# A change to a kernel

A Trainium2 kernel in raw Bass. Each change is traced through the code before it is run; then its result is given, and at the end why.

## The inputs

From the reference program:

~~~python
kernel_name = 'mk_conv_attn_hybrid_d2_conv_nchw256_r2_608108'
~~~

The reference program's inputs, by name, type and shape:

~~~text
x: float32 [8, 128, 32, 32]
L0_conv_wq: float32 [16, 128]
L0_conv_bq: float32 [16]
L0_conv_wk: float32 [16, 128]
L0_conv_bk: float32 [16]
L0_conv_wv: float32 [128, 128]
L0_conv_bv: float32 [128]
L1_attn_g_in_w: float32 [384, 128]
L1_attn_g_in_b: float32 [384]
L1_attn_g_out_w: float32 [128, 128]
L1_attn_g_out_b: float32 [128]
L1_attn_t_in_w: float32 [384, 128]
L1_attn_t_in_b: float32 [384]
L1_attn_t_out_w: float32 [128, 128]
L1_attn_t_out_b: float32 [128]
L1_attn_fus_w1: float32 [256, 256]
L1_attn_fus_b1: float32 [256]
L1_attn_fus_w2: float32 [128, 256]
L1_attn_fus_b2: float32 [128]
L1_attn_ffn_w1: float32 [256, 128]
L1_attn_ffn_b1: float32 [256]
L1_attn_ffn_w2: float32 [128, 256]
L1_attn_ffn_b2: float32 [128]
L1_attn_gn_g: float32 [128]
L1_attn_gn_b: float32 [128]
L1_attn_fn_g: float32 [128]
L1_attn_fn_b: float32 [128]
L1_ffn_gate_w: float32 [128, 8]
L1_ffn_gate_b: float32 [8]
L1_ffn_w1: float32 [8, 128, 512]
L1_ffn_b1: float32 [8, 512]
L1_ffn_w2: float32 [8, 512, 128]
L1_ffn_b2: float32 [8, 128]
~~~

## The kernel

This version passes the check below. Parts that the changes do not touch are left out, as marked.

~~~python
from contextlib import ExitStack
import numpy as np
import concourse.bass as bass
from concourse import mybir
F32 = mybir.dt.float32
BF16 = mybir.dt.bfloat16
U32 = mybir.dt.uint32
ALU = mybir.AluOpType
ACT = mybir.ActivationFunctionType
AX = mybir.AxisListType
P = 128
B = 8
N = 1024
C = 128
NT = N // P
HT = NT // 2
HN = N // 2
D = 16
HEADS = C // D
QH = 4
# ... lines 21 to 30 left out
KROWS = TERMS * D
KM = KROWS + 3
GROUPS = 2 * NT
TILES = GROUPS * QH
E = 8
# ... lines 36 to 39 left out
ROW = C + 4
# ... lines 41 to 46 left out
NORM_STEPS = HT + 3
# ... lines 48 to 50 left out
HEAD_USES = (
    [("x_tokens", h) for h in range(2)] + [("conv_qk", h) for h in range(2)]
    + [("conv_v", h) for h in range(2)] + [("conv_max", t) for t in range(2 * NT)] + [("conv_guard",)]
    + [u for h in range(2) for u in
# ... lines 55 to 61 stand in the diff
HEAD_TURNS = [(len(HEAD_USES) + 1) // 2, len(HEAD_USES) // 2]
TAIL_USES = (
    [("o_tokens", q, h) for q in range(QUADS) for h in range(2)]
    + [("o_channels", w, h) for w in range(2) for h in range(2)]
    + [("fuse1", m, h) for h in range(2) for m in range(2)] + [("fuse2", h) for h in range(2)]
    + [("x1_channels", h) for h in range(2)]
    + [("ffn1", m, h) for h in range(2) for m in range(2)] + [("ffn2", h) for h in range(2)]
    + [("n2_channels", h) for h in range(2)] + [("logits",), ("ranks",)]
# ... lines 70 to 96 stand in the diff
    for n in range(TILES):
        while has_next and done < TILES and n >= 8 and done < (n - 8) * TILES / 48:
            s.append((ahead, ("max_tile", next_quad, done)))
            done += 1
        s.append((0, ("score_tile", quad, n)))
        if n % QH == QH - 1 and n >= QH:
            s.append((0, ("pv_group", quad, n // QH - 1)))
            if n // QH - 1 == NT - 1:
                s.append((0, ("o_copy", quad, 0)))
    if has_next:
# ... lines 107 to 143 stand in the diff
    x_b = x.rearrange("b c h w -> b c (h w)")
    out_b = out.rearrange("b c h w -> b c (h w)")
    parts_d = nc.dram_tensor("parts_d", [B, 3, 3, C, N], BF16).ap()
# ... lines 147 to 152 stand in the diff
    with ctx:
        def sb(name, shape, dt=F32):
            return ctx.enter_context(nc.sbuf_tensor(name, shape, dt))
        def sem(name):
            return ctx.enter_context(nc.semaphore(name))
        bank = [ctx.enter_context(nc.psum_tensor(f"bank{i}", [P, HN], F32)) for i in range(8)]
# ... lines 159 to 162 left out
        tail_ps = bank[7]
# ... lines 164 to 172 left out
        gT = sb("gT", [P, 3, C])
# ... lines 174 to 194 left out
        t_tok = sb("t_tok", [P, NT, C])
        a_tok = sb("a_tok", [P, NT, C])
        a_cm = sb("a_cm", [P, N])
# ... lines 198 to 226 left out
        t_old = sb("t_old", [P, NT, C])
        a_old = sb("a_old", [P, NT, C])
# ... lines 229 to 232 left out
        x1 = sb("x1", [P, NT, C])
        stats2 = sb("stats2", [P, HT, 6])
        mv2 = sb("mv2", [P, HT, 3])
        rstd2 = sb("rstd2", [P, HT])
        rows = sb("rows", [P, NT, ROW])
# ... lines 238 to 269 left out
        weights_filled = sem("weights_filled")
# ... lines 271 to 277 stand in the diff
        split_out = sem("split_out")
# ... lines 279 to 285 left out
        a_made = sem("a_made")
# ... lines 287 to 303 left out
        tail_full = sem("tail_full")
        tail_free = sem("tail_free")
        hid_made = sem("hid_made")
        bias_added = sem("bias_added")
        norm2_step = sem("norm2_step")
        norm2_rstd = sem("norm2_rstd")
        u_normed = sem("u_normed")
# ... lines 311 to 313 left out
        t2_made = sem("t2_made")
        t2_out = sem("t2_out")
        n2_made = sem("n2_made")
# ... lines 317 to 341 left out
        def after(eng, s, count):
            if not isinstance(count, int) or count > 0:
                eng.wait_ge(s, count)
        def head_fill(pe, b, use):
            k = HEAD_BANK[use]
            after(pe, head_free[k], b * HEAD_TURNS[k] + HEAD_TURN[use])
            return head_ps[k], head_full[k]
        def head_read(eng, b, use):
            k = HEAD_BANK[use]
            after(eng, head_full[k], b * HEAD_TURNS[k] + HEAD_TURN[use] + 1)
            return head_ps[k], head_free[k]
        def head_done(eng, b, *uses):
            for use in uses:
                k = HEAD_BANK[use]
                after(eng, head_free[k], b * HEAD_TURNS[k] + HEAD_TURN[use] + 1)
# ... lines 357 to 363 stand in the diff
            def take(order, i):
                for ahead, (name, *args) in order:
# ... lines 366 to 375 stand in the diff
        NAT = [("cqk", None, 2 * D), ("cv", wv, P)]
# ... lines 377 to 400 left out
        def _(sp):
# ... lines 402 to 425 left out
            for dst, src in loads:
                sp.dma_start(dst, src).then_inc(weights_in, 16)
# ... lines 428 to 431 left out
            for e in range(E * CT // NT):
                sp.dma_start(rows_d[e * NT * P:(e + 1) * NT * P, :].rearrange("(t p) r -> p t r", p=P),
                             rows[:, :, :]).then_inc(scratch_zeroed, 16)
            def load_x(b):
                if not (isinstance(b, int) and b == 0):
# ... lines 437 to 448 stand in the diff
                sp.dma_start(parts_d[b, w].rearrange("s c n -> c s n")[0:rows_], parts[0:rows_, :, :])\
                  .then_inc(split_out, 16)
            def conv_stacks(b):
                if not (isinstance(b, int) and b == 0):
                    head_done(sp, b - 1, ("conv_exp", 1, NT - 2), ("conv_exp", 1, NT - 1))
                after(sp, split_out, b * 48 + 16)
                for r in range(TERMS):
                    sp.dma_start(cq_stack[D * r:D * r + D, :], parts_d[b, 0, Q_PART[r], 0:D, :])\
                      .then_inc(cstacks_in, 16)
                    sp.dma_start(ck_stack[D * r:D * r + D, :], parts_d[b, 0, K_PART[r], D:2 * D, :])\
                      .then_inc(cstacks_in, 16)
            def conv_guard(b):
                head_done(sp, b, ("conv_guard",))
                for s in range(3):
                    dst = cq_stack[KROWS + s:KROWS + s + 1, :].rearrange("a (t p) -> a t p", p=P)
                    sp.dma_start(dst, cneg_rows[s * NT:s * NT + NT, :]).then_inc(cguard_in, 16)
            def local_qkv(b, i):
# ... lines 466 to 469 left out
            def global_stacks(b, quad):
# ... lines 471 to 474 left out
                for r in range(TERMS):
                    for w, st, part in ((1, q_stack[quad], Q_PART[r]), (2, k_stack[quad], K_PART[r])):
                        src = parts_d[b, w, part].rearrange("(h d) n -> d h n", d=D)
                        sp.dma_start(st[D * r:D * r + D, :, :], src[:, quad * QH:(quad + 1) * QH, :])\
                          .then_inc(gstacks_in[quad], 16)
            def guard(b, quad):
                after(sp, max_free, b * 2 * (TILES + 1) + (quad + 1) * (TILES + 1))
# ... lines 482 to 488 stand in the diff
                    after(sp, out_, (b + 1) * HT * 32)
                after(sp, scratch_zeroed, SCRATCH_LOADS * 16)
                win = bass.AP(kv_d, (b * (N + 2 * PAD) + 2 * g * P) * 2 * C,
                              [[2 * C, P], [P * 2 * C, 2], [1, WIN * 2 * C]])
                sp.dma_start(kv_win[:, :, :, :].rearrange("p i w c -> p i (w c)"), win).then_inc(kv_in, 16)
                sp.dma_start(ql_tok[:, :, :],
                             ql_d[b, 2 * g * P:(2 * g + 2) * P, :].rearrange("(i p) c -> p i c", p=P))\
                  .then_inc(kv_in, 16)
            def norm_t2(b, h):
                if h == 1:
# ... lines 499 to 507 stand in the diff
                sp.wait_ge(ext_full, e * 3)
# ... lines 509 to 528 left out
        def _(pool):
# ... lines 530 to 567 left out
            pool.memset(stats[:, 0, 0:1], 0.0).then_inc(consts_made, 1)
# ... lines 569 to 581 stand in the diff
                for i in range(2):
# ... lines 583 to 588 stand in the diff
                        lprod[:, i, :, :].rearrange("p w (h d) -> p w h d", d=LD),
# ... lines 590 to 602 stand in the diff
                after(pool, affine_step, b * 6 + h * 1 + 1)
                pool.tensor_tensor(x1[:, t, :], x1[:, t, :], wide(BC["gn_b"]), ALU.add).then_inc(x1_made, 1)
                after(pool, x1_made, b * 2 + h + 1)
# ... lines 606 to 612 stand in the diff
                after(pool, affine_step, b * 6 + 2 + 2 * h + 1)
# ... lines 614 to 621 stand in the diff
                for i in range(NT):
# ... lines 623 to 630 stand in the diff
                    if i * P % HN == 0:
                        pool.wait_ge(t2_out, B * 16)
                        pool.wait_ge(ey_made[c], nth)
                    pool.indirect_dma_start(t2_d, bass.IndirectOffsetOnAxis(ap=token_e[:, i:i + 1], axis=0),
                                            y_e[:, i, :], None, bounds_check=last_token, oob_is_err=False,
                                            compute_op=ALU.add).then_inc(ey_out, 16)
        @block.tensor
        def _(pe):
            mm = nc.tensor.matmul
# ... lines 640 to 691 left out
            def conv_pv(b, i):
# ... lines 693 to 697 left out
                for j in range(NT):
                    last = mm(ps[:, 0:C + 1], cprob[:, j, (i % HT) * P:(i % HT + 1) * P], cv_tok[:, j, :],
                              start=(j == 0), stop=(j == NT - 1))
                last.then_inc(full, 1)
            def a_channels(b, h):
                ps, full = head_fill(pe, b, ("a_channels", h))
                after(pe, a_made, b * 2 + h + 1)
                for i in range(HT):
                    last = turn(ps[:, i * P:(i + 1) * P], a_tok[:, HT * h + i, :])
                last.then_inc(full, 1)
            def global_qk(b, w, h):
                ps, full = head_fill(pe, b, ("global_qk", w, h))
                head_done(pe, b, ("a_channels", h))
                mm(ps[:, :], gT[:, w, :], a_cm[:, h * HN:(h + 1) * HN], start=True, stop=True).then_inc(full, 1)
            def local_qkv(b, i):
# ... lines 713 to 723 stand in the diff
            def max_tile(b, quad, n):
# ... lines 725 to 730 left out
            def guard(b, quad):
# ... lines 732 to 735 left out
            def score_tile(b, quad, n):
# ... lines 737 to 742 left out
                half, j = g // NT, g % NT
                mm(score_ps[n % 2][:, :], k_stack[quad][0:KM, h, j * P:(j + 1) * P],
                   q_stack[quad][0:KM, h, half * HN:(half + 1) * HN], start=True, stop=True).then_inc(score_full, 1)
            def pv_group(b, quad, g):
                half, j = g // NT, g % NT
                after(pe, exp_made, b * 2 * TILES + quad * TILES + g * QH + QH)
# ... lines 749 to 755 stand in the diff
                last.then_inc(pv_made, 1)
            def o_tokens(b, quad, h):
                tail_fill_at(b, ("o_tokens", quad, h))
                after(pe, o_copied, b * 4 + quad * 2 + h + 1)
                for i in range(HT):
                    last = turn(tail_ps[:, i * P:(i + 1) * P], o_raw[:, quad, h, i * P:(i + 1) * P])
                last.then_inc(tail_full, 1)
            def tail_fill_at(b, use):
                after(pe, tail_free, tail_count(b, use))
            def o_channels(b, w, h):
                tail_fill_at(b, ("o_channels", w, h))
                if w == 1 and h == 0:
                    after(pe, ol_made, (b + 1) * 4)
                for i in range(HT):
                    t = HT * h + i
                    src = og_tok[:, t, :, :, :].rearrange("p q h d -> p (q h d)") if w == 0 else ol_tok[:, t, :]
                    last = turn(tail_ps[:, i * P:(i + 1) * P], src)
                last.then_inc(tail_full, 1)
            def fuse1(b, m, h):
                tail_fill_at(b, ("fuse1", m, h))
                for k, w in enumerate((fgT, flT)):
                    last = mm(tail_ps[:, :], w[:, m * C:(m + 1) * C], y_cm[:, k, h * HN:(h + 1) * HN],
                              start=(k == 0), stop=(k == 1))
                last.then_inc(tail_full, 1)
# ... lines 780 to 808 left out
            def logits(b):
                tail_fill_at(b, ("logits",))
                for i in range(NT):
                    last = mm(tail_ps[:, i * E:(i + 1) * E], y_cm[:, 1, i * P:(i + 1) * P], gate[:, :],
                              start=True, stop=True)
                last.then_inc(tail_full, 1)
            def ranks(b):
# ... lines 816 to 819 left out
                mm(tail_ps[:, NT * E:2 * NT * E], ones[:, :], oh, start=True, stop=True).then_inc(tail_full, 1)
            walk(pe, dict(x_tokens=x_tokens, conv_qk=conv_qk, conv_v=conv_v, conv_max=conv_max,
                          conv_guard=conv_guard, conv_exp=conv_exp, conv_pv=conv_pv, a_channels=a_channels,
                          global_qk=global_qk, local_qkv=local_qkv, global_v=global_v, max_tile=max_tile,
# ... lines 824 to 830 stand in the diff
                    if c != 1:
                        pe.wait_ge(ext_free, e * 3 + c // 2)
                    for i in range(n // P):
                        last = turn(bank[c % 2][:, i * P:(i + 1) * P], rows_e[:, lo // P + i, 0:C])
                    last.then_inc(ext_full, 1)
# ... lines 836 to 849 left out
                for c, (lo, n) in enumerate(XT_CHUNKS):
# ... lines 851 to 854 left out
                    for i in range(n // P):
                        for f in range(FC):
                            last = mm(bank[6 + c % 2][:, i * C:(i + 1) * C], hid_e[f][:, lo + i * P:lo + (i + 1) * P],
# ... lines 858 to 860 left out
            with pe.Fori(0, B) as b:
                for k in range(2):
                    pe.wait_ge(fin_in[k], b * 16 + 16)
                    pe.wait_ge(fin_made[k], b)
                    for i in range(HT):
                        last = turn(bank[k][:, i * P:(i + 1) * P], fin_tok[k][:, i, :])
                    last.then_inc(fin_full[k], 1)
        @block.scalar
        def _(act):
            def to(dst, src, **kw):
                return nc.scalar.activation(dst, src, ACT.Identity if kw else ACT.Copy, **kw)
            act.wait_ge(weights_used, len(NAT) + 5)
# ... lines 873 to 879 stand in the diff
                ps, free = head_read(act, b, use)
# ... lines 881 to 884 left out
                to(split_x[0:rows_, n], ps[0:rows_, :], bias=bias, scale=scale)\
                    .then_inc(free, 1)
            def conv_qk(b, h):
                split_load(b, ("conv_qk", h), 0, h, 2 * D, cols[0:2 * D, COL["conv"]:COL["conv"] + 1], 1.0)
            def global_qk(b, w, h):
# ... lines 890 to 893 left out
            def conv_guard(b):
                ps, free = head_read(act, b, ("conv_guard",))
                after(act, cguard_in, b * 48)
                to(cneg_rows[:, :], ps[:, :].bitcast(BF16)[0:3 * NT, 0:P]).then_inc(free, 1)
            def conv_exp(b, h, j):
                ps, free = head_read(act, b, ("conv_exp", h, j))
# ... lines 900 to 903 left out
                nc.scalar.activation(cprob[:, j, :], ps[:, :], ACT.Exp).then_inc(free, 1)
# ... lines 905 to 911 stand in the diff
                g, h = n // QH, n % QH
                if h == 0 and not (isinstance(b, int) and b == 0 and quad == 0 and g < 2):
                    after(act, pv_made, b * 2 * GROUPS + quad * GROUPS + g - 1)
                nc.scalar.activation(prob[:, g % 2, h, :], score_ps[n % 2][:, :], ACT.Exp).then_inc(exp_made, 1)
            def o_copy(b, quad, h):
                after(act, pv_made, b * 2 * GROUPS + quad * GROUPS + (h + 1) * NT)
# ... lines 918 to 924 stand in the diff
            def tail_wait(b, use):
                after(act, tail_full, tail_count(b, use) + 1)
            def o_channels(b, w, h):
                tail_wait(b, ("o_channels", w, h))
                to(y_cm[:, w, h * HN:(h + 1) * HN], tail_ps[:, :]).then_inc(tail_free, 1)
            def silu(b, use, count, bias):
                tail_wait(b, use)
# ... lines 932 to 934 left out
                to(half_t[:, :], tail_ps[:, :], bias=bias, scale=0.5).then_inc(tail_free, 1)
            def fuse1(b, m, h):
                silu(b, ("fuse1", m, h), 2 * h + m, hcols[:, 1 + m:2 + m])
            def ffn1(b, m, h):
                silu(b, ("ffn1", m, h), 4 + 2 * h + m, hcols[:, 3 + m:4 + m])
            def x1_channels(b, h):
                tail_wait(b, ("x1_channels", h))
                to(y_cm[:, 0, h * HN:(h + 1) * HN], tail_ps[:, :]).then_inc(tail_free, 1)
            def n2_channels(b, h):
                tail_wait(b, ("n2_channels", h))
                to(y_cm[:, 1, h * HN:(h + 1) * HN], tail_ps[:, :]).then_inc(tail_free, 1)
            def ranks(b):
                after(act, route_step, b * ROUTE_STEPS + 2)
# ... lines 948 to 954 stand in the diff
                to(b1_e[:, :], b1c[:, bass.ds(e * FC, FC)]).then_inc(eb1_made, 1)
                for c, (lo, n) in enumerate(XT_CHUNKS):
# ... lines 957 to 975 left out
        def _(dve):
# ... lines 977 to 1037 left out
            def statistics(src, st, mv_, step, n):
                for i in range(HT):
                    v.bn_stats(st[:, i, :], src[:, i, :]).then_inc(step, 1)
                after(dve, step, n + HT)
                v.tensor_tensor(mv_[:, :, 0], st[:, :, 1], st[:, :, 4], ALU.add)
                v.tensor_tensor(mv_[:, :, 2], st[:, :, 1], st[:, :, 4], ALU.subtract)
                v.tensor_tensor(mv_[:, :, 1], st[:, :, 2], st[:, :, 5], ALU.add).then_inc(step, 1)
                after(dve, step, n + HT + 1)
                v.tensor_scalar(mv_[:, :, 0], mv_[:, :, 0], 0.5, None, ALU.mult)
                v.tensor_scalar(mv_[:, :, 1], mv_[:, :, 1], 1.0 / C, EPS, ALU.mult, ALU.add)
                v.tensor_tensor(mv_[:, :, 2], mv_[:, :, 2], mv_[:, :, 2], ALU.mult).then_inc(step, 1)
                after(dve, step, n + HT + 2)
                v.scalar_tensor_tensor(mv_[:, :, 1], mv_[:, :, 2], 0.25, mv_[:, :, 1], ALU.mult, ALU.add)\
                    .then_inc(step, 1)
            def normalise(dst, src, mv_, rstd_):
                for i in range(HT):
# ... lines 1054 to 1067 stand in the diff
                ps, free = head_read(dve, b, ("local_qkv", i))
                if not (isinstance(b, int) and b == 0 and i < 2):
                    after(dve, lqkv_out[i % 2], b * HT * 32 + i // 2 * 32)
                v.tensor_tensor(lqkv[:, i % 2, :], ps[:, 0:3 * C],
# ... lines 1072 to 1084 stand in the diff
                v.tensor_reduce(gmax[:, h, i, j:j + 1], max_ps[max_bank(quad, n)][:, :], AX.X, ALU.max)\
                    .then_inc(max_free, 1)
            def guard(b, quad):
# ... lines 1088 to 1098 left out
            def tail_wait(b, use):
                after(dve, tail_full, tail_count(b, use) + 1)
            def o_tokens(b, quad, h):
                tail_wait(b, ("o_tokens", quad, h))
                ps = tail_ps[:, :].rearrange("p (t h c) -> p t h c", h=QH, c=CG)
                n = b * 4 + quad * 2 + h
                v.reciprocal(grecip[:, :, :], ps[:, :, :, D]).then_inc(grecip_made, 1)
                after(dve, grecip_made, n + 1)
# ... lines 1107 to 1113 stand in the diff
                                lprod[:, :, :, :].rearrange("p i w (h d) -> p (i w h) d", d=LD), AX.X, ALU.add)\
                    .then_inc(local_step, 1)
                after(dve, local_step, n + 1)
                v.tensor_tensor(ls[:, :, :, :], ls[:, :, :, :], lmask[:, 2 * g:2 * g + 2, :, :], ALU.add)\
                    .then_inc(local_step, 1)
                after(dve, local_step, n + 2)
                v.tensor_reduce(lmx[:, :, :], ls[:, :, :, :].rearrange("p i w h -> p i h w"), AX.X, ALU.max)\
                    .then_inc(local_step, 1)
# ... lines 1122 to 1127 stand in the diff
                after(dve, local_step, n + 5)
                v.reciprocal(lsum[:, :, :], lsum[:, :, :]).then_inc(local_step, 1)
# ... lines 1130 to 1135 stand in the diff
                v.tensor_reduce(ol_tok[:, 2 * g:2 * g + 2, :],
                                lprod[:, :, :, :].rearrange("p i w c -> p i c w"), AX.X, ALU.add).then_inc(ol_made, 1)
            def silu(b, use, m, h):
                tail_done(dve, b, use)
                v.scalar_tensor_tensor(hid[:, m, h * HN:(h + 1) * HN], tanh_t[:, :], 1.0, half_t[:, :],
                                       ALU.add, ALU.mult).then_inc(hid_made, 1)
            def fuse1(b, m, h):
                silu(b, ("fuse1", m, h), m, h)
            def ffn1(b, m, h):
                silu(b, ("ffn1", m, h), m, h)
            def residual(b, use, h):
                tail_wait(b, use)
                t = slice(HT * h, HT * h + HT)
                v.tensor_tensor(x1[:, t, :], tail_ps[:, :].rearrange("p (t c) -> p t c", c=C), a_old[:, t, :],
                                ALU.add).then_inc(tail_free, 1)
            def fuse2(b, h):
# ... lines 1152 to 1154 left out
                residual(b, ("fuse2", h), h)
            def ffn2(b, h):
                after(dve, x1_bias, b * 2 + h + 1)
# ... lines 1158 to 1188 stand in the diff
                k = [0]
# ... lines 1190 to 1193 left out
                v.tensor_tensor(lg[:, :, :], tail_ps[:, 0:NT * E].rearrange("p (t e) -> p t e", e=E),
                                gate_bc[:, None, :].to_broadcast([P, NT, E]), ALU.add)\
                    .then_inc(tail_free, 1)
# ... lines 1197 to 1206 left out
            def ranks(b):
# ... lines 1208 to 1218 left out
                tail_wait(b, ("ranks",))
# ... lines 1220 to 1224 left out
                v.tensor_copy(cum[:, 0, :], cum[:, NT, :]).then_inc(tail_free, 1)
                step(v.tensor_tensor(cand[:, :, :], cand[:, :, :], onehot[:, :, :], ALU.mult))
                step(v.tensor_reduce(rank[:, :], cand[:, :, :], AX.X, ALU.add))
                step(v.tensor_scalar(over[:, :], rank[:, :], float(CAP), STEP_UP, ALU.is_gt, ALU.mult))
                step(v.scalar_tensor_tensor(rank[:, :], idx[:, :], float(CAP), rank[:, :], ALU.mult, ALU.add))
# ... lines 1230 to 1238 stand in the diff
                dve.wait_ge(ey_out, e * CT * 16)
# ... lines 1240 to 1243 left out
                for c, (lo, n) in enumerate(XT_CHUNKS):
# ... lines 1245 to 1247 left out
                    v.tensor_tensor(y, bank[6 + c % 2][:, 0:n].rearrange("p (t c) -> p t c", c=C),
                                    b2_e[:, 0:1, :].to_broadcast([P, nt, C]), ALU.add).then_inc(ey_free, 1)
# ... lines 1250 to 1273 left out
def kernel(**inputs):
# ... lines 1275 to 1280 left out
    for name in _INS:
        a = _np.ascontiguousarray(inputs[name])
        arrays[f"in_{name}_dram"] = a
        args.append(nc.dram_tensor(f"in_{name}_dram", a.shape, _mybir.dt.from_np(a.dtype), kind="ExternalInput").ap())
    for i, (shape, dtype) in enumerate(_OUTS):
        dt = _mybir.dt.from_np(_np.dtype(dtype))
        args.append(nc.dram_tensor(f"out_{i}_dram", shape, dt, kind="ExternalOutput").ap())
# ... lines 1288 to 1290 left out
~~~

## The check

Each version is built for the chip and then run in the instruction-level simulator with its race detector on. The run must end, and the outputs must be finite and agree with the reference within bounds. A version can fail by a data race, a semaphore race, a deadlock, NaN or inf, wrong values, a read of memory that it has not written, or a refusal by the build. The simulator fills memory that was never written with NaN and refuses most reads of bytes that still belong to an earlier tile.

## Change 1, to the kernel above

~~~diff
--- before.py
+++ after.py
@@ -55,7 +55,7 @@
        [("conv_exp", h, j) for j in range(NT)] + [("conv_pv", i) for i in range(HT * h, HT * h + HT)]]
     + [("a_channels", h) for h in range(2)]
     + [("global_qk", w, h) for w in range(2) for h in range(2)]
-    + [("local_qkv", i) for i in range(NT)] + [("global_v", h) for h in range(2)]
+    + [("local_qkv", i) for i in range(NT)]
 )
 HEAD_BANK = {u: n % 2 for n, u in enumerate(HEAD_USES)}
 HEAD_TURN = {u: n // 2 for n, u in enumerate(HEAD_USES)}
@@ -70,27 +70,38 @@
 )
 TAIL_TURN = {u: n for n, u in enumerate(TAIL_USES)}
 TAIL_TURNS = len(TAIL_USES)
-def head_steps():
-    s = [("load_x",), ("hand_over",), ("x_tokens", 0), ("x_tokens", 1), ("conv_qk", 0), ("conv_qk", 1)]
-    s += [("split", 0), ("conv_stacks",), ("conv_v", 0), ("conv_v", 1)]
-    s += [("conv_max", t) for t in range(2 * NT)] + [("conv_guard",)]
+def head_a_steps():
+    s = [("x_tokens", 0), ("x_tokens", 1), ("conv_qk", 0), ("conv_qk", 1), ("split", 0), ("conv_stacks",)]
+    s += [("conv_v", 0), ("conv_v", 1), 20]
+    return s + [("conv_max", t) for t in range(2 * NT)] + [3, ("conv_guard",)]
+def head_b_steps():
+    s = []
     for h in range(2):
-        s += [("conv_exp", h, j) for j in range(NT)]
+        s += [("conv_exp", h, j) for j in range(NT)] + [1]
         s += [("conv_pv", i) for i in range(HT * h, HT * h + HT)]
-    s += [("norm_t", 0), ("norm_t", 1), ("a_channels", 0), ("a_channels", 1)]
+        s += [("stats_t", h), 2, ("norm_t", h)]
+    s += [("keep",), 3, ("a_channels", 0), ("a_channels", 1), 2]
     for w in range(2):
         s += [("global_qk", w, 0), ("global_qk", w, 1), ("split", 1 + w)]
-    s += [("local_qkv", i) for i in range(NT)]
+        s += [("local_qkv", i) for i in range(HT * w, HT * w + HT)]
     return s
-def tail_steps():
+def local_steps():
+    s = []
+    for g in range(NT // 2):
+        s += [("local_dot", g), 5, ("local_max", g), 1, ("local_sum", g), 5, ("local_out", g)]
+    return s
+def tail_a_steps():
     s = [("o_tokens", q, h) for q in range(QUADS) for h in range(2)]
-    s += [("o_channels", w, h) for w in range(2) for h in range(2)]
-    s += [("fuse1", m, h) for h in range(2) for m in range(2)] + [("fuse2", 0), ("fuse2", 1)]
-    s += [("norm_u", 0), ("norm_u", 1), ("x1_channels", 0), ("x1_channels", 1)]
-    s += [("ffn1", m, h) for h in range(2) for m in range(2)] + [("ffn2", 0), ("ffn2", 1)]
-    s += [("norm_v", 0), ("norm_v", 1), ("norm_t2", 0), ("norm_t2", 1), ("n2_channels", 0), ("n2_channels", 1)]
-    s += [("logits",), ("ranks",), ("route",)]
-    return s
+    return s + [("o_channels", w, h) for w in range(2) for h in range(2)]
+def tail_b_steps():
+    s = [("recall",)]
+    s += [("fuse1", m, h) for h in range(2) for m in range(2)] + [1, ("fuse2", 0), ("fuse2", 1)]
+    s += [("stats_u", 0), 2, ("norm_u", 0), ("stats_u", 1), 2, ("norm_u", 1), 6]
+    s += [("x1_channels", 0), 4, ("x1_channels", 1)]
+    s += [("ffn1", m, h) for h in range(2) for m in range(2)] + [1, ("ffn2", 0), ("ffn2", 1)]
+    s += [("stats_v", 0), 2, ("norm_v", 0), ("stats_v", 1), 2, ("norm_v", 1), 8]
+    s += [("stats_t2", 0), 2, ("norm_t2", 0), 4, ("stats_t2", 1), 2, ("norm_t2", 1), 2]
+    return s + [("n2_channels", 0), ("n2_channels", 1), 2, ("logits",), 4, ("ranks",), 4, ("route",)]
 def quad_steps(quad, next_quad, has_next):
     s, done = [], 0
     ahead = 1 if next_quad == 0 else 0
@@ -107,37 +118,56 @@
         s.append((ahead, ("guard", next_quad)))
     s += [(0, ("pv_group", quad, GROUPS - 1)), (0, ("o_copy", quad, 1))]
     return s
-def merge(main, filler):
+def weave(main, *chains):
+    placed = []
+    for c, (ahead, first, last, chain) in enumerate(chains):
+        steps = sum(not isinstance(x, int) for x in chain)
+        room = max(0.0, last - first - sum(x for x in chain if isinstance(x, int)))
+        at = float(first)
+        for x in chain:
+            if isinstance(x, int):
+                at += x
+            else:
+                placed.append((at, c, (ahead, x)))
+                at += room / steps
+    placed.sort(key=lambda x: x[0])
     out, k = [], 0
     for n, step in enumerate(main):
-        while k < len(filler) and k * len(main) <= n * len(filler):
-            out.append(filler[k])
+        while k < len(placed) and placed[k][0] <= n:
+            out.append(placed[k][2])
             k += 1
         out.append(step)
-    return out + filler[k:]
+    return out + [x for _, _, x in placed[k:]]
+def plain(chain, ahead=0):
+    return [(ahead, x) for x in chain if not isinstance(x, int)]
 def first_steps():
-    s = head_steps() + [("global_stacks", 0), ("global_stacks", 1), ("global_v", 0), ("global_v", 1)]
-    s += [("max_tile", 0, t) for t in range(TILES)] + [("guard", 0)]
-    return [(0, x) for x in s]
-def iteration_steps(has_tail, has_head):
-    tail = [(-1, x) for x in tail_steps()] if has_tail else []
-    head = [(1, x) for x in head_steps()] if has_head else []
-    local = [(0, ("local", g)) for g in range(NT // 2)]
+    s = plain([("load_x",)] + head_a_steps()) + plain([("load_x",)], 1) + plain(head_b_steps())
+    s += plain([("global_stacks", 0), ("global_stacks", 1), ("global_v", 0), ("global_v", 1)])
+    main = plain([("max_tile", 0, t) for t in range(TILES)] + [("guard", 0)])
+    return s + weave(main, (1, 0, TILES, head_a_steps()))
+def iteration_steps(has_tail, has_a, has_b):
     seg0 = quad_steps(0, 1, True)
-    seg1 = quad_steps(1, 0, has_head)
-    filler = tail + head
-    n = tail.index((-1, ("o_channels", 1, 1))) + 1 if has_tail else 0
-    out = merge(seg0, filler[:n] + merge(filler[n:], local))
-    if has_head:
+    seg1 = quad_steps(1, 0, has_b)
+    chains = [(0, 14, len(seg0), local_steps())]
+    if has_tail:
+        chains.append((-1, 0, 10, tail_a_steps()))
+    if has_b:
+        chains.append((1, 0, len(seg0), head_b_steps()))
+    out = plain([("load_x",)], 2) if has_a else []
+    out += weave(seg0, *chains)
+    if has_b:
         out += [(1, ("global_stacks", 0))]
-    out += seg1
-    if has_head:
+    chains = []
+    if has_tail:
+        chains.append((-1, 0, len(seg1), tail_b_steps()))
+    if has_a:
+        chains.append((2, 0, len(seg1), head_a_steps()))
+    out += weave(seg1, *chains)
+    if has_b:
         out += [(1, ("global_stacks", 1)), (1, ("global_v", 0)), (1, ("global_v", 1))]
-    else:
-        out += [(1, ("hand_over",))]
     return out
 def last_steps():
-    return [(0, x) for x in tail_steps()]
+    return plain(tail_a_steps() + tail_b_steps())
 def hybrid_kernel(nc, x, wq, bq, wk, bk, wv, bv, g_in_w, g_in_b, g_out_w, g_out_b, t_in_w, t_in_b, t_out_w,
                   t_out_b, fus_w1, fus_b1, fus_w2, fus_b2, ffn_w1, ffn_b1, ffn_w2, ffn_b2, gn_g, gn_b, fn_g,
                   fn_b, gate_w, gate_b, w1, b1, w2, b2, out):
@@ -147,6 +177,7 @@
     kv_d = nc.dram_tensor("kv_d", [B, N + 2 * PAD, 2 * C], F32)
     kv_a = kv_d.ap()
     ql_d = nc.dram_tensor("ql_d", [B, N, C], F32).ap()
+    kept_d = nc.dram_tensor("kept_d", [B, 2, P, NT, C], F32).ap()
     t2_d = nc.dram_tensor("t2_d", [B * N, C], F32).ap()
     rows_d = nc.dram_tensor("rows_d", [E * CAP, ROW], F32).ap()
     ctx = ExitStack()
@@ -271,7 +302,8 @@
         weights_used = sem("weights_used")
         scratch_zeroed = sem("scratch_zeroed")
         x_in = sem("x_in")
-        handed = sem("handed")
+        kept = sem("kept")
+        recalled = sem("recalled")
         head_full = [sem(f"head_full{k}") for k in range(2)]
         head_free = [sem(f"head_free{k}") for k in range(2)]
         split_step = sem("split_step")
@@ -357,7 +389,10 @@
         def tail_done(eng, b, use):
             after(eng, tail_free, tail_count(b, use) + 1)
         def tail_count(b, use):
-            return b * TAIL_TURNS + TAIL_TURN[use]
+            if use[0] == "global_v":
+                return (0 if isinstance(b, int) and b == 0 else (b - 1) * (TAIL_TURNS + 2) + 2) + use[1]
+            last = isinstance(b, int) and b == B - 1
+            return b * (TAIL_TURNS + 2) + (2 if last else 4) + TAIL_TURN[use]
         def max_bank(quad, n):
             return (quad * (TILES + 1) + n) % 2
         def walk(eng, steps):
@@ -366,10 +401,11 @@
                     if name in steps:
                         steps[name](i + ahead if ahead else i, *args)
             take(first_steps(), 0)
-            take(iteration_steps(False, True), 0)
-            with eng.Fori(1, B - 1) as i:
-                take(iteration_steps(True, True), i)
-            take(iteration_steps(True, False), B - 1)
+            take(iteration_steps(False, True, True), 0)
+            with eng.Fori(1, B - 2) as i:
+                take(iteration_steps(True, True, True), i)
+            take(iteration_steps(True, False, True), B - 2)
+            take(iteration_steps(True, False, False), B - 1)
             take(last_steps(), B - 1)
         BIAS_ROWS = ["conv", "gq", "gk", "go", "to", "fus0", "fus1", "ffn0", "ffn1"]
         COL = {n: i for i, n in enumerate(BIAS_ROWS)}
@@ -437,12 +473,14 @@
                     k = HEAD_BANK["conv_v", 1]
                     after(sp, head_full[k], (b - 1) * HEAD_TURNS[k] + HEAD_TURN["conv_v", 1] + 1)
                 sp.dma_start(x_cm[:, :], x_b[b]).then_inc(x_in, 16)
-            def hand_over(b):
-                if isinstance(b, int) and b == 0:
-                    return
-                after(sp, a_made, b * 2)
-                sp.dma_start(t_old[:, :, :], t_tok[:, :, :]).then_inc(handed, 16)
-                sp.dma_start(a_old[:, :, :], a_tok[:, :, :]).then_inc(handed, 16)
+            def keep(b):
+                after(sp, a_made, (b + 1) * 2)
+                sp.dma_start(kept_d[b, 0], t_tok[:, :, :]).then_inc(kept, 16)
+                sp.dma_start(kept_d[b, 1], a_tok[:, :, :]).then_inc(kept, 16)
+            def recall(b):
+                after(sp, kept, (b + 1) * 32)
+                sp.dma_start(t_old[:, :, :], kept_d[b, 0]).then_inc(recalled, 16)
+                sp.dma_start(a_old[:, :, :], kept_d[b, 1]).then_inc(recalled, 16)
             def split(b, w):
                 rows_ = 2 * D if w == 0 else C
                 after(sp, split_step, b * 9 + 3 * w + 3)
@@ -482,7 +520,7 @@
                 for s in range(3):
                     dst = q_stack[quad][KROWS + s:KROWS + s + 1, :, :].rearrange("a h (t p) -> a (h t) p", p=P)
                     sp.dma_start(dst, gneg_rows[s * QH * NT:(s + 1) * QH * NT, :]).then_inc(guard_in[quad], 16)
-            def local(b, g):
+            def local_dot(b, g):
                 if not (isinstance(b, int) and b == 0 and g == 0):
                     after(sp, lpv_made, b * 4 + g)
                 for out_ in lqkv_out:
@@ -499,9 +537,9 @@
                     after(sp, t2_made, (b + 1) * 2)
                     sp.dma_start(t2_d.rearrange("(b t p) c -> b p t c", t=NT, p=P)[b], x1[:, :, :])\
                         .then_inc(t2_out, 16)
-            walk(sp, dict(load_x=load_x, hand_over=hand_over, split=split, conv_stacks=conv_stacks,
+            walk(sp, dict(load_x=load_x, keep=keep, recall=recall, split=split, conv_stacks=conv_stacks,
                           conv_guard=conv_guard, local_qkv=local_qkv, global_stacks=global_stacks, guard=guard,
-                          local=local, norm_t2=norm_t2))
+                          local_dot=local_dot, norm_t2=norm_t2))
             sp.wait_ge(rows_out, B * NT * 16)
             rows_v = rows_d.rearrange("(e t p) r -> e p t r", t=CT, p=P)
             with sp.Fori(0, E) as e:
@@ -569,13 +607,19 @@
             def rms(b, in_, out_, step_sem, step, made_sem):
                 after(pool, step_sem, step)
                 pool.tensor_tensor(out_, in_, half_pow[:, 0:HT], ALU.pow).then_inc(made_sem, 1)
-            def norm_t(b, h):
+            def stats_t(b, h):
                 rms(b, mv[:, :, 1], rstd[:, :], norm_step, b * 2 * NORM_STEPS + (h + 1) * NORM_STEPS, norm_rstd)
-            def norm2(b, k):
+            def tail_rms(b, k):
                 rms(b, mv2[:, :, 1], rstd2[:, :], norm2_step, b * 6 * NORM_STEPS + (k + 1) * NORM_STEPS, norm2_rstd)
             def wide(i, n=HT):
                 return (bc[:, i, :] if isinstance(i, int) else i)[:, None, :].to_broadcast([P, n, C])
-            def local(b, g):
+            def stats_u(b, h):
+                tail_rms(b, h)
+            def stats_v(b, h):
+                tail_rms(b, 2 + h)
+            def stats_t2(b, h):
+                tail_rms(b, 4 + h)
+            def local_dot(b, g):
                 after(pool, kv_in, b * 128 + 32 * (g + 1))
                 if not (isinstance(b, int) and b == 0 and g == 0):
                     after(pool, ol_made, b * 4 + g)
@@ -583,6 +627,7 @@
                     m = pool.tensor_tensor(lprod[:, i, :, :], ql_tok[:, i, None, :].to_broadcast([P, WIN, C]),
                                            kv_win[:, i, :, 0:C], ALU.mult)
                 m.then_inc(lprod_made, 1)
+            def local_sum(b, g):
                 after(pool, local_step, b * 28 + 7 * g + 7)
                 for i in range(2):
                     m = pool.tensor_tensor(
@@ -590,13 +635,12 @@
                         ls[:, i, :, :, None].to_broadcast([P, WIN, LH, LD]),
                         kv_win[:, i, :, C:2 * C].rearrange("p w (h d) -> p w h d", d=LD), ALU.mult)
                 m.then_inc(lpv_made, 1)
-            def o_channels(b, w, h):
-                if w == 0 and h == 0:
-                    after(pool, handed, (b + 1) * 32)
+            def fuse1(b, m, h):
+                if m == 0 and h == 0:
+                    after(pool, recalled, (b + 1) * 32)
                     pool.tensor_tensor(a_old[:, :, :], a_old[:, :, :], wide(BC["fus_b2"], NT), ALU.add)\
                         .then_inc(bias_added, 1)
             def norm_u(b, h):
-                norm2(b, h)
                 t = slice(HT * h, HT * h + HT)
                 after(pool, u_normed, b * 4 + h + 1)
                 pool.tensor_tensor(x1[:, t, :], x1[:, t, :], wide(BC["gn_g"]), ALU.mult).then_inc(affine_step, 1)
@@ -606,7 +650,6 @@
                 tail_done(pool, b, ("fuse2", 1))
                 pool.tensor_tensor(a_old[:, t, :], x1[:, t, :], wide(BC["ffn_b2"]), ALU.add).then_inc(x1_bias, 1)
             def norm_v(b, h):
-                norm2(b, 2 + h)
                 t = slice(HT * h, HT * h + HT)
                 after(pool, u_normed, b * 4 + 2 + h + 1)
                 pool.tensor_tensor(x1[:, t, :], x1[:, t, :], wide(BC["fn_g"]), ALU.mult).then_inc(affine_step, 1)
@@ -614,8 +657,6 @@
                 pool.tensor_tensor(x1[:, t, :], x1[:, t, :], wide(fnb_bc[:, :]), ALU.add).then_inc(affine_step, 1)
                 after(pool, affine_step, b * 6 + 2 + 2 * h + 2)
                 pool.tensor_tensor(x1[:, t, :], x1[:, t, :], t_old[:, t, :], ALU.add).then_inc(t2_made, 1)
-            def norm_t2(b, h):
-                norm2(b, 4 + h)
             def route(b):
                 pool.wait_ge(scratch_zeroed, SCRATCH_LOADS * 16)
                 after(pool, routed, b + 1)
@@ -623,8 +664,8 @@
                     pool.indirect_dma_start(rows_d, bass.IndirectOffsetOnAxis(ap=slot[:, i:i + 1], axis=0),
                                             rows[:, i, :], None, bounds_check=last_slot, oob_is_err=False)\
                         .then_inc(rows_out, 16)
-            walk(pool, dict(norm_t=norm_t, local=local, o_channels=o_channels, norm_u=norm_u, norm_v=norm_v,
-                            norm_t2=norm_t2, route=route))
+            walk(pool, dict(stats_t=stats_t, local_dot=local_dot, local_sum=local_sum, fuse1=fuse1, stats_u=stats_u,
+                            norm_u=norm_u, stats_v=stats_v, norm_v=norm_v, stats_t2=stats_t2, route=route))
             with pool.Fori(1, E + 1) as nth:
                 for i in range(CT):
                     c = i * P // HN
@@ -713,11 +754,11 @@
                 ps, full = head_fill(pe, b, ("local_qkv", i))
                 mm(ps[:, 0:3 * C], a_cm[:, i * P:(i + 1) * P], lT[:, :], start=True, stop=True).then_inc(full, 1)
             def global_v(b, h):
-                ps, full = head_fill(pe, b, ("global_v", h))
+                tail_fill_at(b, ("global_v", h))
                 for i in range(HT):
-                    last = mm(ps[:, i * C:(i + 1) * C], a_cm[:, (HT * h + i) * P:(HT * h + i + 1) * P], gT[:, 2, :],
-                              start=True, stop=True)
-                last.then_inc(full, 1)
+                    last = mm(tail_ps[:, i * C:(i + 1) * C], a_cm[:, (HT * h + i) * P:(HT * h + i + 1) * P],
+                              gT[:, 2, :], start=True, stop=True)
+                last.then_inc(tail_full, 1)
             def max_fill(b, quad, n):
                 if not (isinstance(b, int) and b == 0 and quad == 0 and n < 2):
                     after(pe, max_free, b * 2 * (TILES + 1) + quad * (TILES + 1) + n - 1)
@@ -749,7 +790,7 @@
                 if j == 0:
                     after(pe, o_copied, b * 4 + quad * 2 + half)
                 if quad == 0 and g == 0:
-                    head_done(pe, b, ("global_v", 0), ("global_v", 1))
+                    tail_done(pe, b, ("global_v", 1))
                 for h in range(QH):
                     last = mm(o_ps[CG * h:CG * (h + 1), :], v_tok[:, j, quad * QH + h, :], prob[:, g % 2, h, :],
                               start=(j == 0), stop=(j == NT - 1))
@@ -824,7 +865,7 @@
                           guard=guard, score_tile=score_tile, pv_group=pv_group, o_tokens=o_tokens,
                           o_channels=o_channels, fuse1=fuse1, fuse2=fuse2, x1_channels=x1_channels, ffn1=ffn1,
                           ffn2=ffn2, n2_channels=n2_channels, logits=logits, ranks=ranks))
-            after(pe, tail_free, B * TAIL_TURNS)
+            after(pe, tail_free, B * (TAIL_TURNS + 2))
             with pe.Fori(0, E) as e:
                 pe.wait_ge(erows_in, e * 16 + 16)
                 for c, (lo, n) in enumerate(XT_CHUNKS):
@@ -873,7 +914,7 @@
             def x_tokens(b, h):
                 ps, free = head_read(act, b, ("x_tokens", h))
                 if h == 0 and not (isinstance(b, int) and b == 0):
-                    after(act, handed, b * 32)
+                    after(act, kept, b * 32)
                 to(t_tok[:, HT * h:HT * h + HT, :], ps[:, :].rearrange("p (t c) -> p t c", c=C))\
                     .then_inc(free, 1)
             def split_load(b, use, w, h, rows_, bias, scale):
@@ -905,7 +946,7 @@
             def a_channels(b, h):
                 ps, free = head_read(act, b, ("a_channels", h))
                 if h == 0 and not (isinstance(b, int) and b == 0):
-                    head_done(act, b - 1, ("global_v", 0), ("global_v", 1))
+                    tail_done(act, b - 1, ("global_v", 1))
                 to(a_cm[:, h * HN:(h + 1) * HN], ps[:, :]).then_inc(free, 1)
             def score_tile(b, quad, n):
                 after(act, score_full, b * 2 * TILES + quad * TILES + n + 1)
@@ -918,7 +959,7 @@
                 if not (isinstance(b, int) and b == 0):
                     tail_done(act, b - 1, ("o_tokens", quad, h))
                 to(o_raw[:, quad, h, :], o_ps[:, :]).then_inc(o_copied, 1)
-            def local(b, g):
+            def local_max(b, g):
                 after(act, local_step, b * 28 + 7 * g + 4)
                 nc.scalar.activation(ls[:, :, :, :], ls[:, :, :, :], ACT.Exp, scale=float(1.0 / np.sqrt(LD)))\
                     .then_inc(lexp_made, 1)
@@ -948,7 +989,7 @@
                 nc.scalar.activation(lge[:, :, :], lg[:, :, :], ACT.Exp).then_inc(lexpert, 1)
             walk(act, dict(x_tokens=x_tokens, conv_qk=conv_qk, conv_guard=conv_guard, conv_exp=conv_exp,
                            a_channels=a_channels, global_qk=global_qk, score_tile=score_tile, o_copy=o_copy,
-                           local=local, o_channels=o_channels, fuse1=fuse1, x1_channels=x1_channels, ffn1=ffn1,
+                           local_max=local_max, o_channels=o_channels, fuse1=fuse1, x1_channels=x1_channels, ffn1=ffn1,
                            n2_channels=n2_channels, ranks=ranks))
             with act.Fori(0, E) as e:
                 act.wait_ge(eh_free, e * FC * 3)
@@ -1054,14 +1095,16 @@
                     last = v.tensor_scalar(dst[:, i, 0:C], src[:, i, :], mv_[:, i, 0:1], rstd_[:, i:i + 1],
                                            ALU.subtract, ALU.mult)
                 return last
-            def norm_t(b, h):
+            def stats_t(b, h):
                 t = slice(HT * h, HT * h + HT)
                 head_done(dve, b, ("conv_pv", HT * h + HT - 2), ("conv_pv", HT * h + HT - 1))
-                if h == 0:
-                    after(dve, handed, b * 32)
                 if h == 1 or not (isinstance(b, int) and b == 0):
                     after(dve, a_made, b * 2 + h)
                 statistics(t_tok[:, t, :], stats, mv, norm_step, b * 2 * NORM_STEPS + h * NORM_STEPS)
+            def norm_t(b, h):
+                t = slice(HT * h, HT * h + HT)
+                if h == 0:
+                    after(dve, kept, b * 32)
                 after(dve, norm_rstd, b * 2 + h + 1)
                 normalise(a_tok[:, t, :], t_tok[:, t, :], mv, rstd).then_inc(a_made, 1)
             def local_qkv(b, i):
@@ -1072,13 +1115,13 @@
                                 bc[:, BC["lq"]:BC["lv"] + 1, :].rearrange("p a c -> p (a c)"), ALU.add)\
                     .then_inc(free, 1)
             def global_v(b, h):
-                ps, free = head_read(dve, b, ("global_v", h))
+                after(dve, tail_full, tail_count(b, ("global_v", h)) + 1)
                 if h == 0:
                     after(dve, pv_made, b * 2 * GROUPS)
                 v.tensor_tensor(v_tok[:, HT * h:HT * h + HT, :, 0:D],
-                                ps[:, :].rearrange("p (t h d) -> p t h d", h=HEADS, d=D),
+                                tail_ps[:, :].rearrange("p (t h d) -> p t h d", h=HEADS, d=D),
                                 bc[:, BC["gv"], :].rearrange("p (h d) -> p h d", d=D)[:, None, :, :]
-                                .to_broadcast([P, HT, HEADS, D]), ALU.add).then_inc(free, 1)
+                                .to_broadcast([P, HT, HEADS, D]), ALU.add).then_inc(tail_free, 1)
             def max_tile(b, quad, n):
                 after(dve, max_full, b * 2 * (TILES + 1) + quad * (TILES + 1) + n + 1)
                 h, i, j = n // (2 * NT), n // 2 % NT, n % 2
@@ -1107,7 +1150,7 @@
                 v.tensor_tensor(og_tok[:, HT * h:HT * h + HT, quad, :, :], ps[:, :, :, 0:D],
                                 grecip[:, :, :, None].to_broadcast([P, HT, QH, D]), ALU.mult)\
                     .then_inc(tail_free, 1)
-            def local(b, g):
+            def local_max(b, g):
                 n = b * 28 + 7 * g
                 after(dve, lprod_made, b * 4 + g + 1)
                 v.tensor_reduce(ls[:, :, :, :].rearrange("p i w h -> p (i w h)"),
@@ -1122,6 +1165,8 @@
                 after(dve, local_step, n + 3)
                 v.tensor_tensor(ls[:, :, :, :], ls[:, :, :, :], lmx[:, :, None, :].to_broadcast([P, 2, WIN, LH]),
                                 ALU.subtract).then_inc(local_step, 1)
+            def local_sum(b, g):
+                n = b * 28 + 7 * g
                 after(dve, lexp_made, b * 4 + g + 1)
                 v.tensor_reduce(lsum[:, :, :], ls[:, :, :, :].rearrange("p i w h -> p i h w"), AX.X, ALU.add)\
                     .then_inc(local_step, 1)
@@ -1130,6 +1175,7 @@
                 after(dve, local_step, n + 6)
                 v.tensor_tensor(ls[:, :, :, :], ls[:, :, :, :], lsum[:, :, None, :].to_broadcast([P, 2, WIN, LH]),
                                 ALU.mult).then_inc(local_step, 1)
+            def local_out(b, g):
                 after(dve, lpv_made, b * 4 + g + 1)
                 if g == 0 and not (isinstance(b, int) and b == 0):
                     after(dve, tail_full, tail_count(b - 1, ("o_channels", 1, 1)) + 1)
@@ -1158,31 +1204,36 @@
                 if h == 0:
                     after(dve, x1_bias, b * 2 + 2)
                 residual(b, ("ffn2", h), h)
-            def norm2(b, k, src, dst):
-                n = b * 6 * NORM_STEPS + k * NORM_STEPS
-                statistics(src, stats2, mv2, norm2_step, n)
+            def tail_statistics(b, k, src):
+                statistics(src, stats2, mv2, norm2_step, b * 6 * NORM_STEPS + k * NORM_STEPS)
+            def tail_normalise(b, k, src, dst):
                 after(dve, norm2_rstd, b * 6 + k + 1)
                 return normalise(dst, src, mv2, rstd2)
-            def norm_u(b, h):
-                t = slice(HT * h, HT * h + HT)
+            def half(h):
+                return slice(HT * h, HT * h + HT)
+            def stats_u(b, h):
                 if not (isinstance(b, int) and b == 0 and h == 0):
                     after(dve, n2_made if h == 0 else u_normed, b * 2 if h == 0 else b * 4 + 1)
                 tail_done(dve, b, ("fuse2", h))
-                norm2(b, h, x1[:, t, :], x1[:, t, :]).then_inc(u_normed, 1)
-            def norm_v(b, h):
-                t = slice(HT * h, HT * h + HT)
+                tail_statistics(b, h, x1[:, half(h), :])
+            def norm_u(b, h):
+                tail_normalise(b, h, x1[:, half(h), :], x1[:, half(h), :]).then_inc(u_normed, 1)
+            def stats_v(b, h):
                 after(dve, u_normed, b * 4 + 2 + h)
                 tail_done(dve, b, ("ffn2", h))
-                norm2(b, 2 + h, x1[:, t, :], x1[:, t, :]).then_inc(u_normed, 1)
+                tail_statistics(b, 2 + h, x1[:, half(h), :])
+            def norm_v(b, h):
+                tail_normalise(b, 2 + h, x1[:, half(h), :], x1[:, half(h), :]).then_inc(u_normed, 1)
+            def stats_t2(b, h):
+                after(dve, u_normed if h == 0 else n2_made, b * 4 + 4 if h == 0 else b * 2 + 1)
+                after(dve, t2_made, b * 2 + h + 1)
+                tail_statistics(b, 4 + h, x1[:, half(h), :])
             def norm_t2(b, h):
-                t = slice(HT * h, HT * h + HT)
-                after(dve, u_normed if h == 0 else n2_made, b * 4 + 4 if h == 0 else b * 2 + 1)
                 if h == 0 and not (isinstance(b, int) and b == 0):
                     after(dve, rows_out, b * NT * 16)
                 if h == 0 and isinstance(b, int) and b == 0:
                     after(dve, scratch_zeroed, SCRATCH_LOADS * 16)
-                after(dve, t2_made, b * 2 + h + 1)
-                norm2(b, 4 + h, x1[:, t, :], rows[:, t, :]).then_inc(n2_made, 1)
+                tail_normalise(b, 4 + h, x1[:, half(h), :], rows[:, half(h), :]).then_inc(n2_made, 1)
             def logits(b):
                 tail_wait(b, ("logits",))
                 n = b * ROUTE_STEPS
@@ -1230,9 +1281,11 @@
                 v.scalar_tensor_tensor(slot[:, :], rank[:, :], -1.0, over[:, :], ALU.add, ALU.add).then_inc(routed, 1)
                 assert k[0] == ROUTE_STEPS, k[0]
             walk(dve, dict(split=split, conv_v=conv_v, conv_max=conv_max, conv_guard=conv_guard, conv_pv=conv_pv,
-                           norm_t=norm_t, local_qkv=local_qkv, global_v=global_v, max_tile=max_tile, guard=guard,
-                           o_tokens=o_tokens, local=local, fuse1=fuse1, ffn1=ffn1, fuse2=fuse2, ffn2=ffn2,
-                           norm_u=norm_u, norm_v=norm_v, norm_t2=norm_t2, logits=logits, ranks=ranks))
+                           stats_t=stats_t, norm_t=norm_t, local_qkv=local_qkv, global_v=global_v,
+                           max_tile=max_tile, guard=guard, o_tokens=o_tokens, local_max=local_max,
+                           local_sum=local_sum, local_out=local_out, fuse1=fuse1, ffn1=ffn1, fuse2=fuse2,
+                           ffn2=ffn2, stats_u=stats_u, norm_u=norm_u, stats_v=stats_v, norm_v=norm_v,
+                           stats_t2=stats_t2, norm_t2=norm_t2, logits=logits, ranks=ranks))
             with dve.Fori(1, E + 1) as nth:
                 e = nth - 1
                 dve.wait_ge(erows_in, e * 16 + 16)
~~~

### Trace

1. The hunks in order.
- `HEAD_USES` loses `global_v`. Its tail is now `a_channels`, `global_qk`, `local_qkv`.
- Step lists are split into head_a, head_b, local, tail_a and tail_b. `merge` becomes `weave`, and the iteration runs tail(i-1), head_b(i+1), head_a(i+2).
- DRAM `kept_d` is added; semaphore `handed` gives way to `kept` and `recalled`.
- `tail_count` gains two `global_v` turns per b; the walk has two end iterations.
- SP: `hand_over` becomes `keep` and `recall`. Pool: norms and local work are split, and the bias add moves to `fuse1`.
- `global_v` moves to `tail_ps`, and the final tail wait gets a new count.
- ACT and DVE: waits are renamed, norms and local work are split, and `global_v` is read from `tail_ps`.

2. Sizes: NT = 8, HT = 4, TILES = 16*4 = 64. `HEAD_USES` entries are x_tokens 0-1, conv_qk 2-3, conv_v 4-5, conv_max 6-21, conv_guard 22, then two blocks of 8 conv_exp and 4 conv_pv at 23-46, a_channels 47-48, global_qk 49-52 and local_qkv 53-60. That makes 61 entries. `HEAD_TURNS` = [31, 30]. Each bank keeps its own count per b, so an odd total is consistent.

3. Tail turns, with T = `TAIL_TURNS`. `global_v`(0) takes 0 and 1; `global_v`(1) takes 2 and 3 from `(b - 1) * (TAIL_TURNS + 2) + 2`; tail(0) starts at 4 and ends at T+4. `global_v`(2) starts at (T+2)+2 = T+4 and tail(1) at T+6, which agree. At the end, `global_v`(B-1) starts at (B-2)(T+2)+2, tail(B-2) at (B-2)(T+2)+4 and ends at (B-1)(T+2)+2. Tail(B-1) is called with an int b, so `last` picks 2 and it starts there. The final total B(T+2) matches `after(pe, tail_free, B * (TAIL_TURNS + 2))`. Tail bookkeeping closes.

4. Walk coverage. First steps: load_x(0), a(0), load_x(1), b(0), then a(1) woven. Iteration 0: load_x(2), b(1), a(2). Loop i = 1..B-3: load_x(i+2), b(i+1), a(i+2), ending with a(B-1). Iteration B-2 does b(B-1). Every b gets a then b, in increasing order, which is the order `b * HEAD_TURNS[k]` needs between images.

5. Does the order inside one image also follow `HEAD_USES`? head_a issues x_tokens, conv_qk, conv_v, conv_max and conv_guard: entries 0-22 in order. head_b issues for each h eight conv_exp and four conv_pv, entries 23-46, then a_channels 47-48. These agree.

6. The remaining part of `head_b_steps` is `for w in range(2): s += [("global_qk", w, 0), ("global_qk", w, 1), ("split", 1 + w)]` followed inside the same loop by `s += [("local_qkv", i) for i in range(HT * w, HT * w + HT)]`. The issue order is global_qk(0,0), global_qk(0,1), local_qkv 0-3, global_qk(1,0), global_qk(1,1), local_qkv 4-7. `HEAD_USES` instead keeps all four global_qk before every local_qkv: `[("global_qk", w, h) for w in range(2) for h in range(2)]` and then `[("local_qkv", i) for i in range(NT)]`. Turns are assigned from that list, not from the step list.

7. Numbers at b = 0:
- global_qk(0,0): entry 49, bank 1, turn 24.
- global_qk(0,1): entry 50, bank 0, turn 25.
- global_qk(1,0): entry 51, bank 1, turn 25.
- global_qk(1,1): entry 52, bank 0, turn 26.
- local_qkv 0: entry 53, bank 1, turn 26.

PE reaches local_qkv 0 directly after global_qk(0,1), since `split` is not a PE step. `head_fill` runs `after(pe, head_free[k], b * HEAD_TURNS[k] + HEAD_TURN[use])`, so PE waits for head_free[1] >= 26.

8. Which increments can arrive? Bank 1 has been filled by entries 1, 3, ..., 49, which is 25 uses. Each reader releases its use once, so head_free[1] stops at 25. The 26th would come from ACT reading global_qk(1,0), and that read waits for head_full[1] >= 26. PE's 26th increment of head_full[1] would come on local_qkv 0's own matmul, behind this wait, and global_qk(1,0) stands behind local_qkv 0 in PE's own stream. The cycle is PE on ACT and ACT on PE.

9. Could another engine break it? DVE's `local_qkv` read waits for head_full[1] >= 27, which is further off. SP and Pool increment no head semaphore in the printed lines. `walk` gives each engine one stream, and `plain` only drops integers, so it does not reorder this first head_b. The block is met in `first_steps`, before any loop and on every schedule.

10. Does a race come first? load_x(1) overwrites `x_cm` only after `head_full[k]` shows conv_v(0,1) done. As conv_v is PE's last printed use of x_cm for b = 0 and the Trainium skill states that matmuls complete in program order, that write is covered. `stats_t`(0,1) waits for a_made 1, so `mv` and `stats` are not overwritten under `normalise`. `keep`(0) waits for a_made >= 2 and only reads `t_tok` and `a_tok`; `x_tokens`(1) lies beyond the blocked step and waits for kept >= 32 anyway.

11. `kept_d[b, 0]` is [P, NT, C], the shape of `t_tok`, and DRAM to SBUF in both directions is a legal DMA. `recall` waits kept >= (b+1)*32, both stores in full, before it reads them. `global_v` writes 4*128 = 512 fp32 columns, exactly one bank of `tail_ps`, and DVE may read it. No refusal shows here. The full semaphore list is left out, and the net growth is one.

12. Remaining places, briefly. The `recalled` wait at Pool's `fuse1`(0,0) precedes the bias add on `a_old`. The bodies of `fuse2` and the omitted tail lines are not shown. None of these steps is reached before the stop.

13. Ranking: the order mismatch between `head_b_steps` and `HEAD_USES` is certain at b = 0, with PE needing 26 where only 25 can exist. No race or bad value is found ahead of it. The forecast is that PE, ACT and DVE wait on each other for ever at the first local_qkv.

Verdict before the run: it deadlocks (chance of passing: 3 in 100).

### Result

The version deadlocked.

~~~text
DeadlockException: Deadlock detected!
simulate(): machine quiescent with 28 timeline(s) still parked — deadlock:
  core 0 I-1039: parked on SemWait { wait: SyncWait { sync_type: semaphore, id: 138, ant_name: Some("kv_in"), wait_mode: sem_ge_imm, wait_value: Some(32), wait_reg: None }, receive_overhead_ns: 35 }
  core 0 I-153: parked on SemWait { wait: SyncWait { sync_type: semaphore, id: 113, ant_name: Some("head_free1"), wait_mode: sem_ge_imm, wait_value: Some(27), wait_reg: None }, receive_overhead_ns: 0 }
  core 0 I-1721: parked on SemWait { wait: SyncWait { sync_type: semaphore, id: 113, ant_name: Some("head_free1"), wait_mode: sem_ge_imm, wait_value: Some(26), wait_reg: None }, receive_overhead_ns: 29 }
[cut]
~~~

## Trying a fix

Steps 6 to 8 found it: I-1039's `kv_in` >= 32 is downstream, I-153's `head_free1` >= 27 fits completion of `local_qkv` 0, and I-1721's 26 fits its PE fill. `HEAD_USES` must supply the order that `head_b_steps` issues; the cut list shows no more.

~~~diff
--- before.py
+++ after.py
@@ -55,6 +55,6 @@
        [("conv_exp", h, j) for j in range(NT)] + [("conv_pv", i) for i in range(HT * h, HT * h + HT)]]
     + [("a_channels", h) for h in range(2)]
-    + [("global_qk", w, h) for w in range(2) for h in range(2)]
-    + [("local_qkv", i) for i in range(NT)]
+    + [u for w in range(2) for u in
+       [("global_qk", w, h) for h in range(2)] + [("local_qkv", i) for i in range(HT * w, HT * w + HT)]]
 )
 HEAD_BANK = {u: n % 2 for n, u in enumerate(HEAD_USES)}
~~~

Entries 49 to 60 now follow the issue order, so `local_qkv` 0 takes bank 1, turn 25, and needs only the 25 releases before it. The totals stay 31 and 30, and bank alternation still holds across images. The tail list already matches its steps. The risk is a fault hidden behind the first stop, in the reordered `kept`, `recalled` or `tail_ps` work or in left-out waits; the printed waits order these, so passing is likelier than not. Chance of passing: 77 in 100.

The patched version passed the check.

The passing run confirms that the order mismatch was the fault and that the printed check finds none behind it; the patched version was not run on a chip. The patch cures the fault: it renumbers the uses and adds no wait. It keeps the new interleaving of `global_qk`, `split` and `local_qkv` and gives up no part of the change. No other printed use list departs from its steps. The try's sentence that "bank alternation still holds across images" is false: with 61 entries each image starts and ends on bank 0, so that bank is filled twice in a row where two images meet. The separate counts of 31 and 30 turns per image keep the waits right all the same.

## Why change 1 failed

The rule comes from the code. `HEAD_TURN` numbers each bank use by its place in `HEAD_USES`, and `head_fill` waits for that many releases, so PE must issue each bank's uses in that list's order.

Before the change, `head_steps` put all four `global_qk` ahead of the `local_qkv` steps, as the list did.

A chip run was not made. The wait cannot be satisfied by the code's own counts, and the Trainium skill's page on debugging hangs lists unsatisfiable semaphore waits as a cause of kernel hangs, so a chip would hang too.

The trace in hindsight. The forecast of a deadlock was right, and steps 6 to 8 decided it.

Step 13 is false in "PE, ACT and DVE wait on each other for ever". The cycle is PE and ACT, as step 8 says; DVE is held behind it with its wait for `head_full[1]` >= 27, and neither of the two needs DVE to break it.

Step 10 is false in calling `conv_v` PE's "last printed use of x_cm": no printed PE line names `x_cm`, so that part rested on left-out bodies. Step 12 left the unshown tail lines open. The failing run stopped before that work; the patched version ran through it and passed the check.

To carry over. When a reordering change leaves turn numbers computed from a separate use list, compare the producer's issue order with that list entry by entry, per bank, and recount the releases available at the first entry that differs.
